# A change to a kernel

A Trainium2 kernel in raw Bass. Each change is traced through the code before it is run; then its result is given, and at the end why.

## The inputs

The reference program's inputs, by name, type and shape:

~~~text
x: float32 [32, 128, 256]
ctx_1024: float32 [32, 128, 256]
g_xattn: float32 [1]
g_ffn: float32 [1]
L0_xattn_Wi: float32 [256, 256]
L0_xattn_bi: float32 [256]
L0_xattn_Wg: float32 [256, 256]
L0_xattn_bg: float32 [256]
L0_xattn_A: float32 [256, 256]
L0_xattn_Bm: float32 [256, 256]
L0_xattn_Wo: float32 [256, 256]
L0_xattn_bo: float32 [256]
L0_xattn_decay: float32 [1, 16, 1]
L0_ffn_W1: float32 [1024, 256]
L0_ffn_b1: float32 [1024]
L0_ffn_W2: float32 [256, 1024]
L0_ffn_b2: float32 [256]
~~~

## The kernel

This version passes the check below. Parts that the changes do not touch are left out, as marked.

~~~python
import concourse.bass as bass
from concourse import mybir
from contextlib import ExitStack
def build(nc, x_in, ctx_in, wsq_in, w1_in, w2_in, cols_in, rows_in, out):
    f32 = mybir.dt.float32
    f32r = mybir.dt.float32r
    f16 = mybir.dt.float16
    bf16 = mybir.dt.bfloat16
    i32 = mybir.dt.int32
    ALU = mybir.AluOpType
    ACT = mybir.ActivationFunctionType
    AX = mybir.AxisListType
    P = 128
    NC, _, TILES, D = x_in.shape
    K = D // P
    B = ctx_in.shape[3]
    T = ctx_in.shape[4]
    N = B * T
    F = w1_in.shape[2] // P
    PAIRS = F // 2
    LN_EPS, Q_EPS = 1e-5, 1e-5
    STATE_SCALE = 2.0 ** 4
    OUT_SCALE = 2.0 ** 12
    NORM_SCALE = 2.0 ** 10
    WEIGHT_TOP = 2.0 ** 8
    HIDDEN_TOP = 2.0 ** 13
    HIDDEN_BOUND = float(D)
    assert K == 2 and T * B * K <= 512 and TILES * P == N and F % 2 == 0 and NC % 2 == 0
    C_BI, C_BG, C_DECAY, C_B1 = 0, K, 2 * K, 3 * K
    C_GX, C_GF = 3 * K + F, 3 * K + F + 1
    NCOLS = 3 * K + F + 2
    WI, WG, BM, WA, WO = range(5)
    ctx = ExitStack()
    with ctx:
        def sb(name, shape, dt=f32):
            return ctx.enter_context(nc.sbuf_tensor(name, shape, dt))
        def sem(name):
            return ctx.enter_context(nc.semaphore(name))
# ... lines 39 to 45 left out
        wo_hi, wo_lo = sb("wo_hi", [P, K, D], f16), sb("wo_lo", [P, K, D], f16)
        w1_raw, w2_raw = sb("w1_raw", [P, K, F * P]), sb("w2_raw", [P, F, D])
        w1_q, w2_q = sb("w1_q", [P, K, F * P], bf16), sb("w2_q", [P, F, D], bf16)
# ... lines 49 to 52 left out
        bo_g, b2_g = sb("bo_g", [P, D]), sb("b2_g", [P, D])
        b1_s = sb("b1_s", [P, F])
        ident = sb("ident", [P, P])
        ones = sb("ones", [P, P])
        idle = sb("idle", [P, D], bf16)
        minus_half, eps = sb("minus_half", [P, TILES]), sb("eps", [P, TILES])
# ... lines 59 to 67 left out
        gate_sc = sb("gate_sc", [P, 2])
# ... lines 69 to 73 left out
        x_res = sb("x_res", [P, 2, TILES, D])
# ... lines 75 to 88 left out
        state = sb("state", [P, 2, K, N])
        m_hi, m_lo = sb("m_hi", [P, K, B], f16), sb("m_lo", [P, K, B], f16)
        m_all = sb("m_all", [P, K, B])
        s_hi, s_lo = sb("s_hi", [P, K, N], f16), sb("s_lo", [P, K, N], f16)
        x1 = sb("x1", [P, 2, TILES, D])
        st2, mv2 = sb("st2", [P, TILES, 6]), sb("mv2", [P, TILES, 2])
        ve2, rs2 = sb("ve2", [P, TILES]), sb("rs2", [P, TILES])
        xh2 = sb("xh2", [P, TILES, D])
        xt_hi = sb("xt_hi", [P, 2, K, N], f16)
        xt_lo = sb("xt_lo", [P, 2, K, N], f16)
        hid = sb("hid", [P, 2, 2, N])
        h_hi, h_lo = sb("h_hi", [P, F, N], f16), sb("h_lo", [P, F, N], f16)
        y = sb("y", [P, 2, TILES, D])
        def bank(name):
            return ctx.enter_context(nc.psum_tensor(name, [P, 512], f32))
        pre_ps = [bank("pre_ps0"), bank("pre_ps1")]
        ret_ps, inp_ps = bank("ret_ps"), bank("inp_ps")
        hid_ps = [bank("hid_ps0"), bank("hid_ps1")]
        y_ps, att_ps = bank("y_ps"), bank("att_ps")
        cols_in_s, rows_in_s = sem("cols_in_s"), sem("rows_in_s")
        wsq_in_s = [sem(f"wsq_in{n}") for n in range(5)]
        w1_in_s, w2_in_s = sem("w1_in_s"), sem("w2_in_s")
        x_norm_in = [sem("x_norm_in0"), sem("x_norm_in1")]
        x_res_in = [sem("x_res_in0"), sem("x_res_in1")]
        cx_in = [sem("cx_in0"), sem("cx_in1")]
        stored = [sem("stored0"), sem("stored1")]
# ... lines 115 to 128 left out
        step_sum, state_set = sem("step_sum"), sem("state_set")
        s_hi_set, s_lo_set = sem("s_hi_set"), sem("s_lo_set")
        att_sum, x1_set = sem("att_sum"), sem("x1_set")
        bo_added = [sem("bo_added0"), sem("bo_added1")]
        b2_added = [sem("b2_added0"), sem("b2_added1")]
        stats2, mean2, vare2, rstd2, xh2_set = (sem(n) for n in ("stats2", "mean2", "vare2", "rstd2", "xh2_set"))
        xh2_t, xt_hi_set, xt_lo_set = sem("xh2_t"), sem("xt_hi_set"), sem("xt_lo_set")
        hid_sum, hid_set, h_hi_set, h_lo_set = sem("hid_sum"), sem("hid_set"), sem("h_hi_set"), sem("h_lo_set")
        y_sum, y_set = sem("y_sum"), sem("y_set")
        def number(q):
            return 2 * q[0] + q[1] if isinstance(q[0], int) else q[0] * 2 + q[1]
        def plus(q, d):
            return (q[0], q[1] + d)
        def upto(q, per=1, k=None):
            return number(q) * per + (per if k is None else k)
        def landed(q):
            return q[0] * 16 + (q[1] // 2 + 1) * 16
        def exists(q):
            return not isinstance(q[0], int) or 0 <= q[1] < NC
        HEAD, TAIL = 4, 4
        BODIES = NC + 2
        TURNS = (BODIES - HEAD - TAIL) // 2
        def run(eng, body):
            for n in range(HEAD):
                body((0, n))
            with eng.Fori(0, TURNS) as i:
                for u in range(2):
                    body((i, HEAD + u))
            for n in range(BODIES - TAIL, BODIES):
                body((0, n))
        def stages(c):
            if not isinstance(c[0], int):
                return plus(c, 2), plus(c, 1), c, plus(c, -1), plus(c, -2)
            return tuple(plus(c, d) if exists(plus(c, d)) else None for d in (2, 1, 0, -1, -2))
        TERNARY_AT = {(0, 5): (0,), (0, 6): (1,), (0, 7): (2,), (1, 0): (3,), (1, 1): (4,), (1, 3): (5,),
                      (1, 5): (6,), (1, 7): (7,)}
        HIDDEN_SLOTS = (0, 1, 2, 4)
        def quarter(w, n):
            size = F * D // QUARTERS
            return w[:, :, :].rearrange("p k n -> p (k n)")[:, n * size:(n + 1) * size]
        def below_of(n):
            size = F * D // QUARTERS
            return below[:, n * size:(n + 1) * size]
        def step_cols(j):
            return slice(j * B, (j + 1) * B)
        QUARTERS = 4
        PREP = ["zero", "keep", "mx", "mx_t", "mx_d", "bound", "top", "inv", "s_a", "sc", "a_lo", "bm_lo", "aw_lo", "gates_out",
# ... lines 176 to 178 left out
        PPREP = ["wi", "wg", "wo_scaled", "wo"] + [f"below{n}" for n in range(2 * QUARTERS)]
        pdone = {name: n + 1 for n, name in enumerate(PPREP)}
        APREP = ["gates", "wi", "wg", "a", "bm", "aw", "sums", "wo"]
# ... lines 182 to 185 left out
        def _(sp):
            def load_norm(q):
                if exists(plus(q, -2)):
                    sp.wait_ge(xh1_set, upto(plus(q, -2)))
                    sp.wait_ge(squared, upto(plus(q, -2)))
                sp.dma_start(x_norm[:, q[1] % 2, :, :], x_in[number(q)]).then_inc(x_norm_in[q[1] % 2], 16)
                sp.dma_start(cx[:, q[1] % 2, :, :, :], ctx_in[number(q)]).then_inc(cx_in[q[1] % 2], 16)
            load_norm((0, 0))
            for n in (WA, WG, BM):
                sp.dma_start(wsq[n][:, :, :], wsq_in[n]).then_inc(wsq_in_s[n], 16)
            load_norm((0, 1))
            sp.dma_start(rows[:, :, :], rows_in).then_inc(rows_in_s, 16)
            sp.dma_start(w1_raw[:, :, :], w1_in).then_inc(w1_in_s, 16)
            sp.dma_start(w2_raw[:, :, :], w2_in).then_inc(w2_in_s, 16)
            def store(q):
                sp.wait_ge(y_set, upto(q))
                sp.dma_start(out[number(q)], y[:, q[1] % 2, :, :]).then_inc(stored[q[1] % 2], 16)
            def body(c):
                norm, project, chain, attend, ffn = stages(c)
                if norm:
                    load_norm(norm)
                if chain:
                    if exists(plus(chain, -2)):
                        sp.wait_ge(x1_set, upto(plus(chain, -2)))
                    sp.dma_start(x_res[:, c[1] % 2, :, :], x_in[number(chain)]).then_inc(x_res_in[c[1] % 2], 16)
                if exists(plus(c, -3)):
                    store(plus(c, -3))
            run(sp, body)
            store((0, NC - 1))
            for par in range(2):
                sp.wait_ge(stored[par], NC // 2 * 16)
        @block.gpsimd
        def _(pool):
            nc.gpsimd.memset(idle[:, :], 0.0).then_inc(idle_set, 1)
            nc.gpsimd.memset(ident[:, :], 0.0).then_inc(const_set, 1)
            nc.gpsimd.memset(ones[:, :], 1.0).then_inc(const_set, 1)
            nc.gpsimd.memset(minus_half[:, :], -0.5)
            nc.gpsimd.memset(eps[:, :], LN_EPS).then_inc(const_set, 1)
            nc.gpsimd.memset(state[:, 1, :, N - B:N], 0.0).then_inc(const_set, 1)
            pool.wait_ge(const_set, 4)
            nc.gpsimd.affine_select(out=ident[:, :], in_=ident[:, :], compare_op=ALU.not_equal, fill=1.0,
                                    base=0, pattern=[[-1, P]], channel_multiplier=1).then_inc(const_set, 1)
            def rstd1_of(q):
                pool.wait_ge(mean1, upto(q))
                nc.gpsimd.tensor_tensor(ve1[:, :], mv1[:, :, 1], eps[:, :], ALU.add).then_inc(vare1, 1)
                pool.wait_ge(vare1, upto(q))
                if exists(plus(q, -1)):
                    pool.wait_ge(xh1_set, upto(plus(q, -1)))
                nc.gpsimd.tensor_tensor(rs1[:, :], ve1[:, :], minus_half[:, :], ALU.pow).then_inc(rstd1, 1)
            def low(name, whole, high, part):
                pool.wait_ge(act_prep, adone[name])
                high = high[:, :, :] if high.dtype == f16 else high[:, :, :].bitcast(f32)
                nc.gpsimd.tensor_tensor(part[:, :, :], whole[:, :, :], high, ALU.subtract).then_inc(pool_prep, 1)
            rstd1_of((0, 0))
            low("wi", wsq[WI], wi_hi, wi_lo)
            low("wg", wsq[WG], wg_hi, wg_lo)
            rstd1_of((0, 1))
            pool.wait_ge(dve_prep, done["sc"])
            nc.gpsimd.tensor_scalar(wo_scaled[:, :, :], wsq[WO][:, :, :], S_WO, None, ALU.mult).then_inc(pool_prep, 1)
            pool.wait_ge(pool_prep, pdone["wo_scaled"])
            def find_below(lo, hi):
                pool.wait_ge(dve_prep, done["thr_n"])
                for n in range(lo, hi):
                    w, piece = n // QUARTERS, n % QUARTERS
                    nc.gpsimd.tensor_scalar(below_of(n), quarter((w1_raw, w2_raw)[w], piece), thr_n[:, w:w + 1],
                                            None, ALU.is_lt).then_inc(pool_prep, 1)
            def body(c):
                norm, project, chain, attend, ffn = stages(c)
                if norm:
                    rstd1_of(norm)
                if isinstance(c[0], int) and c[1] == 0:
                    low("wo", wo_scaled, wo_hi, wo_lo)
                    find_below(0, 6)
                if isinstance(c[0], int) and c[1] == 1:
                    find_below(6, 8)
                if attend:
                    if chain:
                        pool.wait_ge(x_res_in[chain[1] % 2], landed(chain))
                    pool.wait_ge(mean2, upto(attend))
                    nc.gpsimd.tensor_tensor(ve2[:, :], mv2[:, :, 1], eps[:, :], ALU.add).then_inc(vare2, 1)
                    pool.wait_ge(vare2, upto(attend))
                    nc.gpsimd.tensor_tensor(rs2[:, :], ve2[:, :], minus_half[:, :], ALU.pow).then_inc(rstd2, 1)
                    pool.wait_ge(const_set, 5)
                    pool.wait_ge(xh2_set, upto(attend))
                    pool.dma_start(x1[:, attend[1] % 2, :, :], b2_g[:, :].unsqueeze(1).to_broadcast([P, TILES, D]),
                                   accum_op=ALU.add).then_inc(b2_added[attend[1] % 2], 16)
                if chain:
                    if isinstance(c[0], int) and c[1] == 0:
                        pool.wait_ge(dve_prep, done["gates_out"])
                    if not attend:
                        pool.wait_ge(x_res_in[chain[1] % 2], landed(chain))
                    pool.dma_start(x_res[:, chain[1] % 2, :, :], bo_g[:, :].unsqueeze(1).to_broadcast([P, TILES, D]),
                                   accum_op=ALU.add).then_inc(bo_added[chain[1] % 2], 16)
            run(pool, body)
        @block.scalar
        def _(act):
            act.dma_start(wsq[WI][:, :, :], wsq_in[WI]).then_inc(wsq_in_s[WI], 16)
            act.dma_start(cols[:, :], cols_in).then_inc(cols_in_s, 16)
            act.dma_start(wsq[WO][:, :, :], wsq_in[WO]).then_inc(wsq_in_s[WO], 16)
            act.wait_ge(const_set, 4)
            nc.scalar.activation(unused[:, :], ones[:, 0:1], ACT.Sigmoid)
            act.wait_ge(cols_in_s, 16)
            nc.scalar.activation(gates[:, :], cols[:, C_GX:C_GX + 2], ACT.Tanh).then_inc(act_prep, 1)
            def square(q):
                act.wait_ge(cx_in[q[1] % 2], landed(q))
                if exists(plus(q, -1)):
                    act.wait_ge(r_set, upto(plus(q, -1)))
                nc.scalar.activation(cx2[:, :, :, :], cx[:, q[1] % 2, :, :, :], ACT.Square).then_inc(squared, 1)
            square((0, 0))
            act.wait_ge(wsq_in_s[WI], 16)
            nc.scalar.copy(wi_hi[:, :, :], wsq[WI][:, :, :]).then_inc(act_prep, 1)
            act.wait_ge(wsq_in_s[WG], 16)
            nc.scalar.copy(wg_hi[:, :, :], wsq[WG][:, :, :]).then_inc(act_prep, 1)
            def ret_high(q):
                act.wait_ge(ret_set, upto(q))
                nc.scalar.copy(ret_hi[:, :, :], ret[:, :, :]).then_inc(ret_hi_set, 1)
            def inp_out(q):
                act.wait_ge(inp_sum, upto(q))
                for m in range(K):
                    last = nc.scalar.activation(inp[:, m, :], inp_ps[:, m * N:(m + 1) * N], ACT.Identity,
                                                bias=cols[:, C_BI + m:C_BI + m + 1])
                last.then_inc(inp_set, 1)
                act.wait_ge(inp_set, upto(q))
                nc.scalar.copy(inp_hi[:, :, :], inp[:, :, :]).then_inc(inp_hi_set, 1)
            def gate_out(q):
                act.wait_ge(gate_sum, upto(q))
                for m in range(K):
                    last = nc.scalar.activation(gate[:, q[1] % 2, m, :], ret_ps[:, m * N:(m + 1) * N], ACT.Sigmoid,
                                                bias=cols[:, C_BG + m:C_BG + m + 1])
                last.then_inc(gate_set, 1)
            def rest_high(q):
                act.wait_ge(rest_set, upto(q))
                nc.scalar.copy(rest_hi[:, :, :], rest[:, :, :]).then_inc(rest_hi_set, 1)
            def state_high(q):
                act.wait_ge(state_set, upto(q, T))
                nc.scalar.mul(s_hi[:, :, :], state[:, q[1] % 2, :, :], OUT_SCALE).then_inc(s_hi_set, 1)
            def normed_high(q):
                act.wait_ge(xh2_t, upto(q))
                nc.scalar.mul(xt_hi[:, q[1] % 2, :, :], att_ps[:, :].rearrange("p (k n) -> p k n", k=K), NORM_SCALE).then_inc(xt_hi_set, 1)
            def hidden(q, p):
                act.wait_ge(hid_sum, upto(q, PAIRS, p + 1))
                if p >= 2:
                    act.wait_ge(h_lo_set, upto(q, PAIRS, p - 1))
                elif exists(plus(q, -1)):
                    act.wait_ge(h_lo_set, upto(plus(q, -1), PAIRS, PAIRS + p - 1))
                for u in range(2):
                    last = nc.scalar.activation(hid[:, p % 2, u, :], hid_ps[p % 2][:, u * N:(u + 1) * N], ACT.Relu,
                                                bias=b1_s[:, 2 * p + u:2 * p + u + 1])
                last.then_inc(hid_set, 1)
            def hidden_high(q, p):
                act.wait_ge(hid_set, upto(q, PAIRS, p + 1))
                nc.scalar.copy(h_hi[:, 2 * p:2 * p + 2, :], hid[:, p % 2, :, :]).then_inc(h_hi_set, 1)
            def tanh_step(q, j):
                act.wait_ge(step_sum, upto(q, T, j + 1))
                nc.scalar.activation(state[:, q[1] % 2, :, step_cols(j)],
                                     pre_ps[q[1] % 2][:, :].rearrange("p (k n) -> p k n", k=K)[:, :, step_cols(j)],
                                     ACT.Tanh, scale=I_CH).then_inc(state_set, 1)
            def half_sum(n):
                w = (w1_raw[:, :, :].rearrange("p k n -> p (k n)") if n < 2 else
                     w2_raw[:, :, :].rearrange("p f n -> p (f n)"))
                act.wait_ge(w1_in_s if n < 2 else w2_in_s, 16)
                size = F * D // 2
                return nc.scalar.activation(w_abs[:, n, :], w[:, n % 2 * size:(n % 2 + 1) * size], ACT.Abs,
                                            accum_out=gsum[:, n:n + 1])
            def scaled_high(high, weight, by):
                act.wait_ge(wsq_in_s[weight], 16)
                nc.scalar.mul(high[:, :, :], wsq[weight][:, :, :], by).then_inc(act_prep, 1)
            ret_high((0, 0))
            square((0, 1))
            act.wait_ge(dve_prep, done["s_a"])
            scaled_high(a_hi, WA, S_A)
            inp_out((0, 0))
            act.wait_ge(dve_prep, done["sc"])
            scaled_high(bm_hi, BM, S_CH)
            scaled_high(aw_hi, WA, S_CH)
            gate_out((0, 0))
            rest_high((0, 0))
            half_sum(0)
            half_sum(1)
            def body(c):
                norm, project, chain, attend, ffn = stages(c)
                peeled = c[1] if isinstance(c[0], int) else None
                if attend:
                    state_high(attend)
                for j in range(T):
                    if chain:
                        tanh_step(chain, j)
                    if j == 1 and project:
                        ret_high(project)
                    if j in HIDDEN_SLOTS and ffn:
                        hidden(ffn, HIDDEN_SLOTS.index(j))
                        hidden_high(ffn, HIDDEN_SLOTS.index(j))
                    if j == 3 and project:
                        inp_out(project)
                    if j == 5:
                        if project:
                            gate_out(project)
                        if norm:
                            square(norm)
                    if j == 6:
                        if project:
                            rest_high(project)
                        if attend:
                            normed_high(attend)
                    if peeled == 0:
                        if j == 0:
                            half_sum(2)
                        if j == 1:
                            half_sum(3).then_inc(act_prep, 1)
                        if j == 2:
                            scaled_high(wo_hi, WO, S_WO)
                    for n in TERNARY_AT.get((peeled, j - 1) if j else (None if peeled is None else peeled - 1, T - 1), ()):
                        if n < QUARTERS:
                            act.wait_ge(dve_prep, done[f"sign{n}"])
                            nc.scalar.mul(quarter(w1_q, n), quarter(w1_raw, n), S_W1).then_inc(act_prep, 1)
            run(act, body)
        @block.vector
        def _(dve):
            def prep(name, ins):
                ins.then_inc(dve_prep, 1)
                dve.wait_ge(dve_prep, done[name])
            def norm_stats(q):
                dve.wait_ge(x_norm_in[q[1] % 2], landed(q))
                for t in range(TILES):
                    last = nc.vector.bn_stats(st1[:, t, :], x_norm[:, q[1] % 2, t, :])
                last.then_inc(stats1, 1)
                dve.wait_ge(stats1, upto(q))
            def norm_mean(q):
                for t in range(TILES):
                    last = nc.vector.bn_aggr(mv1[:, t, :], st1[:, t, :])
                last.then_inc(mean1, 1)
# ... lines 417 to 424 left out
            def scan(q):
# ... lines 426 to 433 left out
                nc.vector.tensor_tensor_scan(r[:, :, :, :].rearrange("p k b t -> p (k b t)"),
                                             keep[:, :, :, :].rearrange("p k b t -> p (k b t)"),
                                             cx2[:, :, :, :].rearrange("p k b t -> p (k b t)"),
                                             0.0, ALU.mult, ALU.add).then_inc(r_set, 1)
            def retain(q):
                dve.wait_ge(xh1_t, upto(q))
                dve.wait_ge(r_set, upto(q))
                nc.vector.tensor_tensor(ret[:, :, :].rearrange("p k (t b) -> p k t b", t=T),
                                        ret_ps[:, :].rearrange("p (k t b) -> p k t b", k=K, t=T),
                                        r[:, :, :, :].rearrange("p k b t -> p k t b"), ALU.mult).then_inc(ret_set, 1)
            def ret_low(q):
                dve.wait_ge(ret_hi_set, upto(q))
                nc.vector.tensor_tensor(ret_lo[:, :, :], ret[:, :, :], ret_hi[:, :, :].bitcast(f32),
                                        ALU.subtract).then_inc(ret_lo_set, 1)
            def inp_low(q):
                dve.wait_ge(inp_hi_set, upto(q))
                nc.vector.tensor_tensor(inp_lo[:, :, :], inp[:, :, :], inp_hi[:, :, :].bitcast(f32),
                                        ALU.subtract).then_inc(inp_lo_set, 1)
            def rest_all(q):
                dve.wait_ge(gate_set, upto(q))
                nc.vector.scalar_tensor_tensor(out=rest[:, :, :], in0=gate[:, q[1] % 2, :, :], scalar=1.0,
                                               in1=inp[:, :, :], op0=ALU.subtract, op1=ALU.mult,
                                               reverse0=True).then_inc(rest_set, 1)
            def rest_low(q):
                dve.wait_ge(rest_hi_set, upto(q))
                nc.vector.tensor_tensor(rest_lo[:, :, :], rest[:, :, :], rest_hi[:, :, :].bitcast(f32),
                                        ALU.subtract).then_inc(rest_lo_set, 1)
# ... lines 461 to 479 left out
            def state_low(q):
                dve.wait_ge(s_hi_set, upto(q))
                nc.vector.scalar_tensor_tensor(out=s_lo[:, :, :], in0=state[:, q[1] % 2, :, :], scalar=OUT_SCALE,
                                               in1=s_hi[:, :, :], op0=ALU.mult, op1=ALU.subtract).then_inc(s_lo_set, 1)
            def residual(q):
                par = q[1] % 2
                dve.wait_ge(bo_added[par], landed(q))
                dve.wait_ge(att_sum, upto(q))
                nc.vector.scalar_tensor_tensor(out=x1[:, par, :, :], in0=att_ps[:, :].rearrange("p (t d) -> p t d", t=TILES),
                                               scalar=gate_sc[:, 0:1], in1=x_res[:, par, :, :],
                                               op0=ALU.mult, op1=ALU.add).then_inc(x1_set, 1)
            def x1_stats(q):
                dve.wait_ge(x1_set, upto(q))
                for t in range(TILES):
                    last = nc.vector.bn_stats(st2[:, t, :], x1[:, q[1] % 2, t, :])
                last.then_inc(stats2, 1)
                dve.wait_ge(stats2, upto(q))
            def x1_mean(q):
                for t in range(TILES):
                    last = nc.vector.bn_aggr(mv2[:, t, :], st2[:, t, :])
                last.then_inc(mean2, 1)
            def x1_apply(q):
                dve.wait_ge(rstd2, upto(q))
                for t in range(TILES):
                    last = nc.vector.tensor_scalar(xh2[:, t, :], x1[:, q[1] % 2, t, :], mv2[:, t, 0:1], rs2[:, t:t + 1],
                                                   ALU.subtract, ALU.mult)
                last.then_inc(xh2_set, 1)
            def normed_low(q):
                dve.wait_ge(xt_hi_set, upto(q))
                nc.vector.scalar_tensor_tensor(out=xt_lo[:, q[1] % 2, :, :], in0=att_ps[:, :].rearrange("p (k n) -> p k n", k=K),
                                               scalar=NORM_SCALE, in1=xt_hi[:, q[1] % 2, :, :],
                                               op0=ALU.mult, op1=ALU.subtract).then_inc(xt_lo_set, 1)
            def hidden_low(q, p):
                dve.wait_ge(h_hi_set, upto(q, PAIRS, p + 1))
                nc.vector.tensor_tensor(h_lo[:, 2 * p:2 * p + 2, :], hid[:, p % 2, :, :],
                                        h_hi[:, 2 * p:2 * p + 2, :], ALU.subtract).then_inc(h_lo_set, 1)
            def finish(q):
                dve.wait_ge(b2_added[q[1] % 2], landed(q))
                if exists(plus(q, -2)):
                    dve.wait_ge(stored[q[1] % 2], landed(plus(q, -2)))
                dve.wait_ge(y_sum, upto(q))
                nc.vector.scalar_tensor_tensor(out=y[:, q[1] % 2, :, :], in0=y_ps[:, :].rearrange("p (t d) -> p t d", t=TILES),
                                               scalar=gate_sc[:, 1:2], in1=x1[:, q[1] % 2, :, :],
                                               op0=ALU.mult, op1=ALU.add).then_inc(y_set, 1)
            def scaled_low(name, high, part, weight, by):
                dve.wait_ge(act_prep, adone[name])
                high = high[:, :, :] if high.dtype == f16 else high[:, :, :].bitcast(f32)
                prep(f"{name}_lo", nc.vector.scalar_tensor_tensor(out=part[:, :, :], in0=wsq[weight][:, :, :],
                                                                  scalar=by, in1=high, op0=ALU.mult,
                                                                  op1=ALU.subtract))
            prep("zero", nc.vector.memset(keep[:, :, :, :], 0.0))
            norm_stats((0, 0))
            norm_mean((0, 0))
            dve.wait_ge(cols_in_s, 16)
# ... lines 534 to 579 left out
            def sums_of_partition():
                dve.wait_ge(act_prep, adone["sums"])
                prep("gpart", nc.vector.tensor_reduce(gpart[:, :], gsum[:, :].rearrange("p (w h) -> p w h", w=2),
                                                                  AX.X, ALU.add))
            def threshold():
                dve.wait_ge(pe_prep, 3)
                prep("gmean", nc.vector.tensor_scalar(thr[:, :], y_ps[:, 0:2], 1.0 / (F * P * D), Q_EPS,
                                                      ALU.mult, ALU.add))
                prep("thr", nc.vector.tensor_scalar(thr[:, :], thr[:, :], 0.5, None, ALU.mult))
                prep("thr_n", nc.vector.tensor_scalar(thr_n[:, :], thr[:, :], -1.0, None, ALU.mult))
            def ternary(n):
                w, piece = n // QUARTERS, n % QUARTERS
                raw = quarter((w1_raw, w2_raw)[w], piece)
                dve.wait_ge(pool_prep, pdone[f"below{n}"])
                prep(f"sign{n}", nc.vector.scalar_tensor_tensor(out=quarter((w1_raw, w2_q)[w], piece), in0=raw,
                                                                scalar=thr[:, w:w + 1], in1=below_of(n),
                                                                op0=ALU.is_gt, op1=ALU.subtract))
            def body(c):
                norm, project, chain, attend, ffn = stages(c)
                peeled = c[1] if isinstance(c[0], int) else None
                for j in range(T):
# ... lines 601 to 641 left out
                        if norm:
                            scan(norm)
                    if j == 7:
                        if project:
                            rest_low(project)
                        if attend:
                            normed_low(attend)
                        if ffn:
                            finish(ffn)
                    if peeled == 0:
                        if j == 2:
                            sums_of_partition()
                        if j == 3:
                            threshold()
                    for n in TERNARY_AT.get((peeled, j), ()):
                        ternary(n)
            run(dve, body)
        @block.tensor
        def _(pe):
            def parts(out_of, w_hi, w_lo, v_hi, v_lo, start=True, stop=True, blocks=range(K)):
                for m in blocks:
                    cut = slice(m * P, (m + 1) * P)
                    terms = [(w, v, k) for k in range(K) for w, v in ((w_hi, v_hi), (w_hi, v_lo), (w_lo, v_hi))]
                    for n, (w, v, k) in enumerate(terms):
                        last = nc.tensor.matmul(out_of(m), w[:, k, cut], v[:, k, :],
                                                start=start and n == 0 and (m == 0 or stop),
                                                stop=stop and n == len(terms) - 1,
                                                skip_group_check=not stop or not start)
                return last
            def normed_t(q):
                pe.wait_ge(xh1_set, upto(q))
                for t in range(TILES):
                    for k in range(K):
# ... lines 675 to 677 left out
            def inp_product(q):
                pe.wait_ge(ret_lo_set, upto(q))
                parts(lambda m: inp_ps[:, m * N:(m + 1) * N], wi_hi, wi_lo, ret_hi, ret_lo).then_inc(inp_sum, 1)
            def gate_product(q):
                pe.wait_ge(inp_lo_set, upto(q))
                parts(lambda m: ret_ps[:, m * N:(m + 1) * N], wg_hi, wg_lo, inp_hi, inp_lo).then_inc(gate_sum, 1)
            def from_inp(q, m):
                if m == 0 and exists(plus(q, -2)):
                    pe.wait_ge(state_set, upto(plus(q, -2), T))
                parts(lambda m: pre_ps[q[1] % 2][:, m * N:(m + 1) * N], bm_hi, bm_lo, inp_hi, inp_lo,
                      start=True, stop=False, blocks=(m,))
            def from_rest(q):
                pe.wait_ge(rest_lo_set, upto(q))
                parts(lambda m: pre_ps[q[1] % 2][:, m * N:(m + 1) * N], aw_hi, aw_lo, rest_hi, rest_lo,
                      start=False, stop=False)
            def step(q, j):
                pe.wait_ge(m_hi_set, upto(q, T, j + 1))
                for m in range(K):
                    for k in range(K):
# ... lines 697 to 717 left out
            def x1_t(q):
                pe.wait_ge(xh2_set, upto(q))
                for t in range(TILES):
                    for k in range(K):
                        last = nc.tensor.transpose(att_ps[:, k * N + t * P:k * N + (t + 1) * P],
                                                   xh2[:, t, k * P:(k + 1) * P], ident[:, :])
                last.then_inc(xh2_t, 1)
            def hidden_product(q, p):
                if p == 0:
                    pe.wait_ge(xt_lo_set, upto(q))
                if p >= 2:
                    pe.wait_ge(hid_set, upto(q, PAIRS, p - 1))
                elif exists(plus(q, -1)):
                    pe.wait_ge(hid_set, upto(plus(q, -1), PAIRS, PAIRS + p - 1))
                par = q[1] % 2
                for u in range(2):
                    cut = slice((2 * p + u) * P, (2 * p + u + 1) * P)
                    terms = [(v, k) for k in range(K) for v in (xt_hi, xt_lo)]
                    for n, (v, k) in enumerate(terms):
                        last = nc.tensor.matmul(hid_ps[p % 2][:, u * N:(u + 1) * N], w1_q[:, k, cut], v[:, par, k, :],
                                                start=n == 0, stop=n == len(terms) - 1)
                last.then_inc(hid_sum, 1)
            def y_product(q, f):
                if f == 0 and exists(plus(q, -1)):
                    pe.wait_ge(y_set, upto(plus(q, -1)))
                pe.wait_ge(h_lo_set, upto(q, PAIRS, f // 2 + 1))
                for t in range(TILES):
                    for h in (h_hi, h_lo):
                        last = nc.tensor.matmul(y_ps[:, t * D:(t + 1) * D], h[:, f, t * P:(t + 1) * P], w2_q[:, f, :],
                                                start=f == 0 and t == 0 and h is h_hi,
                                                stop=f == F - 1 and h is h_lo, skip_group_check=True)
                if f == F - 1:
                    last.then_inc(y_sum, 1)
            def keep_warm(n):
                for _ in range(n):
                    nc.tensor.matmul(hid_ps[1][:, 0:D], idle[:, 0:P], idle[:, :], start=True, stop=True)
            WARM = {"start": 38, "mx": 6, "top": 4, "inp": 16, "bm": 8}
            WARM_STEP = (6, 4)
            pe.wait_ge(idle_set, 1)
            keep_warm(WARM["start"])
            pe.wait_ge(const_set, 5)
            normed_t((0, 0))
            pe.wait_ge(dve_prep, done["mx"])
            nc.tensor.transpose(att_ps[0:3, 0:P], mx[:, :], ident[:, :]).then_inc(pe_prep, 1)
            keep_warm(WARM["mx"])
            pe.wait_ge(dve_prep, done["mx_d"])
            nc.tensor.matmul(y_ps[:, 0:3], ones[0:3, :], mx_d[:, :], start=True, stop=True).then_inc(pe_prep, 1)
            keep_warm(WARM["top"])
            pe.wait_ge(pool_prep, pdone["wi"])
            inp_product((0, 0))
            keep_warm(WARM["inp"])
            pe.wait_ge(pool_prep, pdone["wg"])
            gate_product((0, 0))
            pe.wait_ge(dve_prep, done["bm_lo"])
            from_inp((0, 0), 0)
            from_inp((0, 0), 1)
            keep_warm(WARM["bm"])
            pe.wait_ge(dve_prep, done["aw_lo"])
            from_rest((0, 0))
            def body(c):
                norm, project, chain, attend, ffn = stages(c)
                peeled = c[1] if isinstance(c[0], int) else None
                for j in range(T):
                    if chain:
                        step(chain, j)
                    if ffn and j < PAIRS:
                        if peeled == 2 and j == 0:
                            pe.wait_ge(act_prep, adone[f"w1_q{QUARTERS - 1}"])
                        hidden_product(ffn, j)
                    if j == 0 and project:
                        normed_t(project)
                    if j < TILES and attend:
                        if peeled == 1 and j == 0:
                            pe.wait_ge(pool_prep, pdone["wo"])
                        output_product(attend, j)
                    if j == 2 and project:
                        inp_product(project)
                    if j == 4 and project:
                        gate_product(project)
                    if ffn:
                        if peeled == 2 and j == 3:
                            pe.wait_ge(dve_prep, done[f"sign{2 * QUARTERS - 1}"])
                        for f in {3: (0, 1), 4: (2,), 5: (3, 4, 5), 6: (6, 7)}.get(j, ()):
                            y_product(ffn, f)
                    if j == 5 and attend:
                        x1_t(attend)
                    if project:
                        if j == 6:
                            from_inp(project, 0)
                        if j == 7:
                            from_inp(project, 1)
                            from_rest(project)
                    if peeled == 0 and j == 2:
                        pe.wait_ge(dve_prep, done["gpart"])
                        nc.tensor.matmul(y_ps[:, 0:2], ones[:, :], gpart[:, :], start=True,
                                         stop=True).then_inc(pe_prep, 1)
                    if peeled in (0, 1):
                        keep_warm(WARM_STEP[peeled])
            run(pe, body)
def kernel(x, ctx_1024, g_xattn, g_ffn, L0_xattn_Wi, L0_xattn_bi, L0_xattn_Wg, L0_xattn_bg, L0_xattn_A,
           L0_xattn_Bm, L0_xattn_Wo, L0_xattn_bo, L0_xattn_decay, L0_ffn_W1, L0_ffn_b1, L0_ffn_W2, L0_ffn_b2):
    import numpy as np
    import concourse.bacc as bacc
    from concourse.bass_utils import run_bass_kernel_spmd
    P, T = 128, 8
    x, ctx = np.asarray(x), np.asarray(ctx_1024)
    B, S, D = x.shape
    NC, K, TILES = S // T, D // P, T * B // P
    STEPS = T // TILES
    def lhs_t(w):
        t = np.asarray(w).T
        return np.ascontiguousarray(t.reshape(t.shape[0] // P, P, t.shape[1]).transpose(1, 0, 2))
    def column(v):
        return np.asarray(v).reshape(-1, P).T
    decay = np.repeat(np.asarray(L0_xattn_decay).reshape(-1), D // L0_xattn_decay.shape[1])
    gates = np.broadcast_to(np.concatenate([np.asarray(g_xattn), np.asarray(g_ffn)])[None, :], (P, 2))
    arrays = {
        "x_in": x.reshape(B, NC, TILES, STEPS, D).transpose(1, 3, 0, 2, 4).reshape(NC, P, TILES, D),
        "ctx_in": ctx.reshape(B, NC, T, K, P).transpose(1, 4, 3, 0, 2),
        "wsq_in": np.stack([lhs_t(w) for w in (L0_xattn_Wi, L0_xattn_Wg, L0_xattn_Bm, L0_xattn_A, L0_xattn_Wo)]),
        "w1_in": lhs_t(L0_ffn_W1),
        "w2_in": lhs_t(L0_ffn_W2),
        "cols_in": np.concatenate([column(L0_xattn_bi), column(L0_xattn_bg), column(decay), column(L0_ffn_b1), gates],
                                  axis=1),
        "rows_in": np.broadcast_to(np.stack([np.asarray(L0_xattn_bo), np.asarray(L0_ffn_b2)])[None], (P, 2, D)),
    }
    nc = bacc.Bacc("TRN2", target_bir_lowering=False, num_devices=1)
    arrays = {n: np.ascontiguousarray(a) for n, a in arrays.items()}
    args = [nc.dram_tensor(n, a.shape, mybir.dt.from_np(a.dtype), kind="ExternalInput").ap() for n, a in arrays.items()]
    args.append(nc.dram_tensor("y_out", (NC, P, TILES, D), mybir.dt.float32, kind="ExternalOutput").ap())
    build(nc, *args)
    result = run_bass_kernel_spmd(nc, [arrays], core_ids=[0]).results[0]["y_out"]
    return np.ascontiguousarray(result.reshape(NC, STEPS, B, TILES, D).transpose(2, 0, 3, 1, 4).reshape(B, S, D))
~~~

## The check

Each version is built for the chip and then run in the instruction-level simulator with its race detector on. The run must end, and the outputs must be finite and agree with the reference within bounds. A version can fail by a data race, a semaphore race, a deadlock, NaN or inf, wrong values, a read of memory that it has not written, or a refusal by the build. The simulator fills memory that was never written with NaN and refuses most reads of bytes that still belong to an earlier tile.

## Change 1, to the kernel above

~~~diff
--- before.py
+++ after.py
@@ -99,6 +99,7 @@
         hid = sb("hid", [P, 2, 2, N])
         h_hi, h_lo = sb("h_hi", [P, F, N], f16), sb("h_lo", [P, F, N], f16)
         y = sb("y", [P, 2, TILES, D])
+        end_hi, end_lo = sb("end_hi", [P, F, N], f16), sb("end_lo", [P, F, N], f16)
         def bank(name):
             return ctx.enter_context(nc.psum_tensor(name, [P, 512], f32))
         pre_ps = [bank("pre_ps0"), bank("pre_ps1")]
@@ -135,6 +136,12 @@
         xh2_t, xt_hi_set, xt_lo_set = sem("xh2_t"), sem("xt_hi_set"), sem("xt_lo_set")
         hid_sum, hid_set, h_hi_set, h_lo_set = sem("hid_sum"), sem("hid_set"), sem("h_hi_set"), sem("h_lo_set")
         y_sum, y_set = sem("y_sum"), sem("y_set")
+        end_s_hi, end_s_lo, end_att, end_x1 = (sem(n) for n in ("end_s_hi", "end_s_lo", "end_att", "end_x1"))
+        end_stats, end_mean, end_vare, end_rstd = (sem(n) for n in ("end_stats", "end_mean", "end_vare", "end_rstd"))
+        end_xh, end_t, end_xt_hi, end_xt_lo = (sem(n) for n in ("end_xh", "end_t", "end_xt_hi", "end_xt_lo"))
+        end_hid_sum, end_hid, end_h_hi, end_h_lo = (sem(n) for n in ("end_hid_sum", "end_hid", "end_h_hi", "end_h_lo"))
+        end_y_sum, end_y, end_stored = sem("end_y_sum"), sem("end_y"), sem("end_stored")
+        end_b2 = [sem("end_b2_0"), sem("end_b2_1")]
         def number(q):
             return 2 * q[0] + q[1] if isinstance(q[0], int) else q[0] * 2 + q[1]
         def plus(q, d):
@@ -154,7 +161,7 @@
             with eng.Fori(0, TURNS) as i:
                 for u in range(2):
                     body((i, HEAD + u))
-            for n in range(BODIES - TAIL, BODIES):
+            for n in range(BODIES - TAIL, NC):
                 body((0, n))
         def stages(c):
             if not isinstance(c[0], int):
@@ -163,6 +170,11 @@
         TERNARY_AT = {(0, 5): (0,), (0, 6): (1,), (0, 7): (2,), (1, 0): (3,), (1, 1): (4,), (1, 3): (5,),
                       (1, 5): (6,), (1, 7): (7,)}
         HIDDEN_SLOTS = (0, 1, 2, 4)
+        LAST, NEXT = (0, NC - 1), (0, NC - 2)
+        PAR = (NC - 1) % 2
+        END_ATT, END_T, END_Y = (ret_ps, att_ps), (inp_ps, pre_ps[1 - PAR]), (inp_ps, ret_ps)
+        def rows_of(t):
+            return slice(t * P, (t + 1) * P)
         def quarter(w, n):
             size = F * D // QUARTERS
             return w[:, :, :].rearrange("p k n -> p (k n)")[:, n * size:(n + 1) * size]
@@ -211,9 +223,14 @@
                 if exists(plus(c, -3)):
                     store(plus(c, -3))
             run(sp, body)
-            store((0, NC - 1))
-            for par in range(2):
-                sp.wait_ge(stored[par], NC // 2 * 16)
+            store((0, NC - 3))
+            store(NEXT)
+            for t in range(TILES):
+                sp.wait_ge(end_y, t + 1)
+                sp.dma_start(out[number(LAST)][:, t, :], y[:, PAR, t, :]).then_inc(end_stored, 16)
+            sp.wait_ge(stored[1 - PAR], NC // 2 * 16)
+            sp.wait_ge(stored[PAR], (NC // 2 - 1) * 16)
+            sp.wait_ge(end_stored, TILES * 16)
         @block.gpsimd
         def _(pool):
             nc.gpsimd.memset(idle[:, :], 0.0).then_inc(idle_set, 1)
@@ -277,6 +294,14 @@
                     pool.dma_start(x_res[:, chain[1] % 2, :, :], bo_g[:, :].unsqueeze(1).to_broadcast([P, TILES, D]),
                                    accum_op=ALU.add).then_inc(bo_added[chain[1] % 2], 16)
             run(pool, body)
+            for t in range(TILES):
+                pool.wait_ge(end_mean, t + 1)
+                nc.gpsimd.tensor_tensor(ve2[:, t:t + 1], mv2[:, t, 1:2], eps[:, t:t + 1], ALU.add).then_inc(end_vare, 1)
+                pool.wait_ge(end_vare, t + 1)
+                nc.gpsimd.tensor_tensor(rs2[:, t:t + 1], ve2[:, t:t + 1], minus_half[:, t:t + 1],
+                                        ALU.pow).then_inc(end_rstd, 1)
+                pool.wait_ge(end_xh, t + 1)
+                pool.dma_start(x1[:, PAR, t, :], b2_g[:, :], accum_op=ALU.add).then_inc(end_b2[t], 16)
         @block.scalar
         def _(act):
             act.dma_start(wsq[WI][:, :, :], wsq_in[WI]).then_inc(wsq_in_s[WI], 16)
@@ -362,6 +387,27 @@
             rest_high((0, 0))
             half_sum(0)
             half_sum(1)
+            def end_state_high(t):
+                act.wait_ge(state_set, upto(LAST, T, (t + 1) * (T // TILES)))
+                nc.scalar.mul(s_hi[:, :, rows_of(t)], state[:, PAR, :, rows_of(t)], OUT_SCALE).then_inc(end_s_hi, 1)
+            def end_normed_high(t):
+                act.wait_ge(end_t, t + 1)
+                nc.scalar.mul(xt_hi[:, PAR, :, rows_of(t)], END_T[t][:, 0:K * P].rearrange("p (k n) -> p k n", k=K),
+                              NORM_SCALE).then_inc(end_xt_hi, 1)
+            def end_hidden(t, h):
+                act.wait_ge(end_hid_sum, 2 * t + h + 1)
+                if t == 0:
+                    act.wait_ge(h_lo_set, upto(NEXT, PAIRS, PAIRS - 1 + h))
+                else:
+                    act.wait_ge(end_h_lo, h + 1)
+                whole = hid[:, h, :, :].rearrange("p u n -> p (u n)")
+                for u in range(4):
+                    last = nc.scalar.activation(whole[:, u * P:(u + 1) * P], hid_ps[h][:, u * P:(u + 1) * P], ACT.Relu,
+                                                bias=b1_s[:, 4 * h + u:4 * h + u + 1])
+                last.then_inc(end_hid, 1)
+                act.wait_ge(end_hid, 2 * t + h + 1)
+                nc.scalar.copy(end_hi[:, 4 * h:4 * h + 4, rows_of(t)],
+                               whole.rearrange("p (u n) -> p u n", u=4)).then_inc(end_h_hi, 1)
             def body(c):
                 norm, project, chain, attend, ffn = stages(c)
                 peeled = c[1] if isinstance(c[0], int) else None
@@ -375,6 +421,8 @@
                     if j in HIDDEN_SLOTS and ffn:
                         hidden(ffn, HIDDEN_SLOTS.index(j))
                         hidden_high(ffn, HIDDEN_SLOTS.index(j))
+                    if j == T // TILES and peeled == NC - 1:
+                        end_state_high(0)
                     if j == 3 and project:
                         inp_out(project)
                     if j == 5:
@@ -399,6 +447,19 @@
                             act.wait_ge(dve_prep, done[f"sign{n}"])
                             nc.scalar.mul(quarter(w1_q, n), quarter(w1_raw, n), S_W1).then_inc(act_prep, 1)
             run(act, body)
+            end_state_high(1)
+            for p in (0, 1):
+                hidden(NEXT, p)
+                hidden_high(NEXT, p)
+            end_normed_high(0)
+            for p in (2, 3):
+                hidden(NEXT, p)
+                hidden_high(NEXT, p)
+            end_hidden(0, 0)
+            end_normed_high(1)
+            end_hidden(0, 1)
+            end_hidden(1, 0)
+            end_hidden(1, 1)
         @block.vector
         def _(dve):
             def prep(name, ins):
@@ -521,6 +582,43 @@
                 nc.vector.scalar_tensor_tensor(out=y[:, q[1] % 2, :, :], in0=y_ps[:, :].rearrange("p (t d) -> p t d", t=TILES),
                                                scalar=gate_sc[:, 1:2], in1=x1[:, q[1] % 2, :, :],
                                                op0=ALU.mult, op1=ALU.add).then_inc(y_set, 1)
+            def end_state_low(t):
+                dve.wait_ge(end_s_hi, t + 1)
+                nc.vector.scalar_tensor_tensor(out=s_lo[:, :, rows_of(t)], in0=state[:, PAR, :, rows_of(t)],
+                                               scalar=OUT_SCALE, in1=s_hi[:, :, rows_of(t)],
+                                               op0=ALU.mult, op1=ALU.subtract).then_inc(end_s_lo, 1)
+            def end_residual(t):
+                dve.wait_ge(bo_added[PAR], landed(LAST))
+                dve.wait_ge(y_set, upto((0, NC - 3)))
+                dve.wait_ge(end_att, t + 1)
+                nc.vector.scalar_tensor_tensor(out=x1[:, PAR, t, :], in0=END_ATT[t][:, 0:D], scalar=gate_sc[:, 0:1],
+                                               in1=x_res[:, PAR, t, :], op0=ALU.mult, op1=ALU.add).then_inc(end_x1, 1)
+                dve.wait_ge(end_x1, t + 1)
+                nc.vector.bn_stats(st2[:, t, :], x1[:, PAR, t, :]).then_inc(end_stats, 1)
+                dve.wait_ge(end_stats, t + 1)
+                nc.vector.bn_aggr(mv2[:, t, :], st2[:, t, :]).then_inc(end_mean, 1)
+            def end_apply(t):
+                dve.wait_ge(end_rstd, t + 1)
+                dve.wait_ge(xh2_t, upto(NEXT))
+                nc.vector.tensor_scalar(xh2[:, t, :], x1[:, PAR, t, :], mv2[:, t, 0:1], rs2[:, t:t + 1],
+                                        ALU.subtract, ALU.mult).then_inc(end_xh, 1)
+            def end_normed_low(t):
+                dve.wait_ge(end_xt_hi, t + 1)
+                nc.vector.scalar_tensor_tensor(out=xt_lo[:, PAR, :, rows_of(t)],
+                                               in0=END_T[t][:, 0:K * P].rearrange("p (k n) -> p k n", k=K),
+                                               scalar=NORM_SCALE, in1=xt_hi[:, PAR, :, rows_of(t)],
+                                               op0=ALU.mult, op1=ALU.subtract).then_inc(end_xt_lo, 1)
+            def end_hidden_low(t, h):
+                dve.wait_ge(end_h_hi, 2 * t + h + 1)
+                nc.vector.tensor_tensor(end_lo[:, 4 * h:4 * h + 4, rows_of(t)],
+                                        hid[:, h, :, :].rearrange("p u n -> p (u n)").rearrange("p (u n) -> p u n", u=4),
+                                        end_hi[:, 4 * h:4 * h + 4, rows_of(t)], ALU.subtract).then_inc(end_h_lo, 1)
+            def end_finish(t):
+                dve.wait_ge(end_b2[t], 16)
+                dve.wait_ge(stored[PAR], (NC // 2 - 1) * 16)
+                dve.wait_ge(end_y_sum, t + 1)
+                nc.vector.scalar_tensor_tensor(out=y[:, PAR, t, :], in0=END_Y[t][:, 0:D], scalar=gate_sc[:, 1:2],
+                                               in1=x1[:, PAR, t, :], op0=ALU.mult, op1=ALU.add).then_inc(end_y, 1)
             def scaled_low(name, high, part, weight, by):
                 dve.wait_ge(act_prep, adone[name])
                 high = high[:, :, :] if high.dtype == f16 else high[:, :, :].bitcast(f32)
@@ -648,6 +746,11 @@
                             normed_low(attend)
                         if ffn:
                             finish(ffn)
+                    if peeled == NC - 1:
+                        if j == 5:
+                            end_state_low(0)
+                        if j == 7:
+                            end_residual(0)
                     if peeled == 0:
                         if j == 2:
                             sums_of_partition()
@@ -656,6 +759,23 @@
                     for n in TERNARY_AT.get((peeled, j), ()):
                         ternary(n)
             run(dve, body)
+            end_state_low(1)
+            end_apply(0)
+            hidden_low(NEXT, 0)
+            end_residual(1)
+            hidden_low(NEXT, 1)
+            end_normed_low(0)
+            end_apply(1)
+            hidden_low(NEXT, 2)
+            hidden_low(NEXT, 3)
+            end_hidden_low(0, 0)
+            end_normed_low(1)
+            end_hidden_low(0, 1)
+            finish(NEXT)
+            end_hidden_low(1, 0)
+            end_finish(0)
+            end_hidden_low(1, 1)
+            end_finish(1)
         @block.tensor
         def _(pe):
             def parts(out_of, w_hi, w_lo, v_hi, v_lo, start=True, stop=True, blocks=range(K)):
@@ -748,6 +868,43 @@
                                                 stop=f == F - 1 and h is h_lo, skip_group_check=True)
                 if f == F - 1:
                     last.then_inc(y_sum, 1)
+            def end_output(t):
+                pe.wait_ge(end_s_lo, t + 1)
+                if t == 1:
+                    pe.wait_ge(xt_lo_set, upto(NEXT))
+                terms = [(h, w, k) for k in range(K) for h, w in ((s_hi, wo_hi), (s_hi, wo_lo), (s_lo, wo_hi))]
+                for n, (h, w, k) in enumerate(terms):
+                    last = nc.tensor.matmul(END_ATT[t][:, 0:D], h[:, k, rows_of(t)], w[:, k, :],
+                                            start=n == 0, stop=n == len(terms) - 1)
+                last.then_inc(end_att, 1)
+            def end_transpose(t):
+                pe.wait_ge(end_xh, t + 1)
+                for k in range(K):
+                    last = nc.tensor.transpose(END_T[t][:, k * P:(k + 1) * P], xh2[:, t, k * P:(k + 1) * P], ident[:, :])
+                last.then_inc(end_t, 1)
+            def end_hidden_product(t, h):
+                pe.wait_ge(end_xt_lo, t + 1)
+                if t == 0:
+                    pe.wait_ge(hid_set, upto(NEXT, PAIRS, PAIRS - 1 + h))
+                else:
+                    pe.wait_ge(end_hid, h + 1)
+                for u in range(4):
+                    terms = [(v, k) for k in range(K) for v in (xt_hi, xt_lo)]
+                    for n, (v, k) in enumerate(terms):
+                        last = nc.tensor.matmul(hid_ps[h][:, u * P:(u + 1) * P],
+                                                w1_q[:, k, (4 * h + u) * P:(4 * h + u + 1) * P], v[:, PAR, k, rows_of(t)],
+                                                start=n == 0, stop=n == len(terms) - 1)
+                last.then_inc(end_hid_sum, 1)
+            def end_y_product(t, h):
+                if t == 1:
+                    pe.wait_ge(end_x1, 1)
+                pe.wait_ge(end_h_lo, 2 * t + h + 1)
+                for f in range(4 * h, 4 * h + 4):
+                    for part in (end_hi, end_lo):
+                        last = nc.tensor.matmul(END_Y[t][:, 0:D], part[:, f, rows_of(t)], w2_q[:, f, :],
+                                                start=f == 0 and part is end_hi, stop=f == F - 1 and part is end_lo)
+                if h == 1:
+                    last.then_inc(end_y_sum, 1)
             def keep_warm(n):
                 for _ in range(n):
                     nc.tensor.matmul(hid_ps[1][:, 0:D], idle[:, 0:P], idle[:, :], start=True, stop=True)
@@ -801,6 +958,8 @@
                             y_product(ffn, f)
                     if j == 5 and attend:
                         x1_t(attend)
+                    if j == 6 and peeled == NC - 1:
+                        end_output(0)
                     if project:
                         if j == 6:
                             from_inp(project, 0)
@@ -814,6 +973,27 @@
                     if peeled in (0, 1):
                         keep_warm(WARM_STEP[peeled])
             run(pe, body)
+            hidden_product(NEXT, 0)
+            hidden_product(NEXT, 1)
+            end_output(1)
+            hidden_product(NEXT, 2)
+            end_transpose(0)
+            hidden_product(NEXT, 3)
+            y_product(NEXT, 0)
+            y_product(NEXT, 1)
+            end_hidden_product(0, 0)
+            end_transpose(1)
+            y_product(NEXT, 2)
+            y_product(NEXT, 3)
+            end_hidden_product(0, 1)
+            for f in range(4, F):
+                y_product(NEXT, f)
+            end_hidden_product(1, 0)
+            end_y_product(0, 0)
+            end_hidden_product(1, 1)
+            end_y_product(0, 1)
+            end_y_product(1, 0)
+            end_y_product(1, 1)
 def kernel(x, ctx_1024, g_xattn, g_ffn, L0_xattn_Wi, L0_xattn_bi, L0_xattn_Wg, L0_xattn_bg, L0_xattn_A,
            L0_xattn_Bm, L0_xattn_Wo, L0_xattn_bo, L0_xattn_decay, L0_ffn_W1, L0_ffn_b1, L0_ffn_W2, L0_ffn_b2):
     import numpy as np
~~~

### Trace

1. Hunks in order.
 - Buffers: adds `end_hi`, `end_lo`, f16 `[P, F, N]`.
 - Semaphores: adds the `end_*` set, with `end_b2` as a pair.
 - `run`: the tail now ends at body NC-1, so bodies NC and NC+1 are gone.
 - Constants: `LAST`, `NEXT`, `PAR`, the bank tuples `END_ATT`, `END_T`, `END_Y`, and `rows_of`.
 - SP: stores NC-3 and NC-2, then two per-tile stores on `end_stored`.
 - Pool: per-tile `ve2`/`rs2` and an accumulating DMA into `x1`.
 - ACT: `end_state_high(0)` at j=4 of body NC-1, then an epilogue.
 - DVE: `end_state_low(0)` at j=5, `end_residual(0)` at j=7, then an epilogue.
 - PE: `end_output(0)` at j=6, then an epilogue.

2. Sizes. The code fixes K=2, so D=256 and N is at most 256. Two-entry tuples and `end_b2` fit TILES=2, giving N=256, B=32, T/TILES=4. `HIDDEN_SLOTS` and the y schedule give PAIRS=4, F=8. NC is even, so PAR=1. New SBUF is 8*256*2 = 4 KiB twice; the total cannot be formed, and growth is small.

3. Which work was removed? Body NC-1 holds chain NC-1, attend NC-2, ffn NC-3. Dropped are attend NC-1, ffn NC-2, ffn NC-1 and stores NC-3 onward. `hidden(NEXT, p)`, `y_product(NEXT, f)`, `finish(NEXT)` restore ffn NC-2; the `end_*` functions cover LAST. Body NC-1 of SP still stores NC-4. Parity 0 gets NC/2 stores and parity 1 gets NC/2-1, matching both final waits. `end_stored` is awaited only at 32, the complete total of its two DMAs.

4. Is `s_hi` overwritten while attend NC-2 still needs it? `end_state_high(0)` follows `tanh_step(LAST, 4)`, which waits `step_sum` for step 4. PE issues that step after `output_product(NEXT, 0)` and `(NEXT, 1)`, and the Trainium skill's TensorE page says matmuls complete in program order. The body of `output_product` is left out; its place at j=0,1 is printed. `state_set` (NC-1)*8+4 covers steps 0..3, which are columns 0..127. The second half waits for all eight steps, and step 7 comes after `end_output(0)` on PE.

5. Can j=4..7 of body NC-1 lock up? ACT j=4 needs step 4 and `hidden_product(NC-3, 3)` from PE j=3. `end_state_low(0)` at DVE j=5 then needs only `end_s_hi` 1. PE j=6 needs `end_s_lo` 1. DVE j=7 needs `end_att` 1, `y_set` from the `finish(NC-3)` just above, and `bo_added[1]`. Pool issues that DMA after `xh2_set` of NEXT, which PE's `x1_t` at j=5 already requires. No cycle appears in printed lines; part of the DVE body is left out.

6. PSUM banks, one at a time.
 - `ret_ps` for `end_output(0)`: its last reader was `gate_out(LAST)`; `rest_all` waits `gate_set`, and PE's `from_rest(LAST)` waits `rest_lo_set` behind that.
 - `att_ps` for `end_output(1)`: `pe.wait_ge(xt_lo_set, upto(NEXT))` covers both ACT's and DVE's reads.
 - `inp_ps` for `end_transpose(0)`: `inp_out(LAST)` precedes `gate_product(LAST)` through `inp_lo_set`.
 - `inp_ps` for `end_y_product(0)`: `end_xt_lo` 1, awaited in `end_hidden_product(0, 0)`, ends both readers.
 - `ret_ps` for `end_y_product(1)`: `pe.wait_ge(end_x1, 1)`.
 - `pre_ps[0]` for `end_transpose(1)`: it last held NEXT. PE passes `x1_t(NEXT)`, downstream of `state_high(NEXT)`, which waits all eight tanhs of NEXT. Whether `step` closes its matmul group with a stop flag is left out; `parts` there skips the group check.

7. `hid_ps` and `hid`. `end_hidden_product(0, h)` waits `hid_set` of NEXT at 3+h, meaning pair 2+h, the last user of bank h. For t=1 it waits `end_hid` h+1, the same half of tile 0. `end_hidden(0, h)` waits `h_lo_set` 3+h, so `hidden_low(NEXT, 2+h)` has read `hid[:, h]`; tile 1 waits `end_h_lo` h+1. Each product fills 4*128 = 512 columns, exactly one bank, with its four groups run one after another, so a start flag clearing the bank's bits hurts no open sum. Bias column 4h+u agrees with weight block 4h+u.

8. Epilogue order, by hand. PE runs N0, N1; ACT's `end_state_high(1)` frees DVE's `end_state_low(1)`; Pool's `end_rstd` 1 frees `end_apply(0)`. `hidden_low(NEXT, 0)` follows ACT N0. PE `end_output(1)` has `end_s_lo` 2, giving DVE `end_residual(1)`. PE N2 needs `hid_set` of pair 0; `end_transpose(0)` needs `end_xh` 1. ACT normalises tile 0, and DVE `end_normed_low(0)` follows. Pool, past `end_xh` 1, reaches `end_mean` 2, so `end_apply(1)` runs.

9. Continuing: ACT N2, N3 need `h_lo` pairs 0, 1, done. PE y0, y1, then product (0,0) with `hid_set` pair 2; transpose 1 has `end_xh` 2; y2, y3; product (0,1) with pair 3. ACT (0,0) needs pair 2's `h_lo`; ACT's tile 1 normalise needs `end_t` 2; ACT (0,1) needs pair 3. DVE lows follow in that order. y4..y7 give `y_sum`, then `finish(NEXT)` with `stored[0]` from NC-4. Products (1,0), (1,1) need `end_hid` 1, 2. The counts 2t+h+1 match the issue order (0,0),(0,1),(1,0),(1,1) on all three engines. Every wait is met.

10. `x1`, `xh2`, statistics. `x1[:, 1]` last held NC-3, whose `finish` is awaited by `y_set`. `end_apply` waits `xh2_t` of NEXT. Pool already waited `xh2_set` of NEXT, so `rs2` and `ve2` are free. The `b2_g` DMA waits `end_xh`, and `end_finish` waits its own `end_b2[t]`, so the accumulate page's warning about unordered writes is met; NEXT's accumulate touches the other parity.

11. Same-engine chains on DVE: `x1` to `bn_stats` waits `end_x1`, `bn_stats` to `bn_aggr` waits `end_stats`, and `end_rstd` implies `end_mean`. ACT's copy waits `end_hid`. Pool waits `end_vare`.

12. Are strided halves a hazard? ACT writes `xt_hi` columns 128..255 for each k while PE may read columns 0..127. The bytes are disjoint, as are `state` columns 0..127 against tanh steps 5..7. An exact comparison sees no overlap.

13. First writes and legality: `end_hi` half h is copied before `end_lo`, and both precede `end_h_lo`, which `end_y_product` awaits. `y_product` already mixes f16 and bf16 operands. DVE takes one PSUM tensor per instruction; Pool and DMA touch none. The y group for tile 0 stays open across product (1,1), which targets another bank.

14. Weighing: no fault found. The riskiest access is `end_transpose(1)` into `pre_ps[0]`, closed by the state waits of NEXT that precede `pe.wait_ge(end_xh, t + 1)`. The remaining doubt is the unseen group flags in `step`. A pass is forecast.

Verdict before the run: it passes the check (chance of passing: 87 in 100).

### Result

The version passed the check. It also gave the right result on a Trainium2 chip.

## Why change 1 passed

A near version failed with a data race:

~~~text
RaceCondition: Single-core race (core 0)
WRITE(x1) without proper synchronization with prior op READ(x1) which is DVE instruction #850, but this WRITE is only synchronized with DVE instructions through #847.
Prior Instruction I-1846 : DVE TensorScalarPtr wait:S[y_sum]>=14 out=[dt.float32@y_set+512:[[1024, 128], [1, 512]]] in=[dt.float32@y_ps_set:[[512, 128], [1, 512]], dt.float32@gate_sc_set+1:[[2, 128], [1, 1]], dt.float32@x1_set+512:[[1024, 128], [1, 512]]] op0=AluOpType.mult reverse0=False op1=AluOpType.add reverse1=False apply_transpose=False is_tensor_scalar_addr=False is_scalar_tensor_tensor=True is_tensor_tensor_scan=False negate_second_output=False  update:S[y_set]++1
[cut]
~~~

From that version to this one:

~~~diff
--- before.py
+++ after.py
@@ -590,4 +590,5 @@
             def end_residual(t):
                 dve.wait_ge(bo_added[PAR], landed(LAST))
+                dve.wait_ge(y_set, upto((0, NC - 3)))
                 dve.wait_ge(end_att, t + 1)
                 nc.vector.scalar_tensor_tensor(out=x1[:, PAR, t, :], in0=END_ATT[t][:, 0:D], scalar=gate_sc[:, 0:1],
~~~

The easiest place to break is `end_residual(0)`, added at j=7 of the last body directly after `finish(ffn)`. Both work on parity 1 of `x1`: `finish` of NC-3 reads it as `in1`, then `end_residual(0)` writes tile 0 of it. The line `dve.wait_ge(y_set, upto((0, NC - 3)))` makes the write follow that read's `update:S[y_set]++1`.

The near version differs by that line alone. Its message names a read by DVE instruction #850, which waits `S[y_sum]>=14` and reads `x1_set+512`. `finish(q)` waits number+1, so 14 means chunk 13, NC is 16, and the offset 512 is parity 1. The printed part of the message does not name the write. It is `end_residual(0)`: the added line stands only in `end_residual`, and the call for tile 1 comes after a wait on `end_x1`, which a DVE instruction later than #850 raises. Its remaining waits do not cover that read: `bo_added` comes from Pool's queue, and `end_att` follows from `end_state_low(0)` at j=5 and from `x1_t(NEXT)`, which waits `xh2_set`. The DVE instructions behind these waits all precede `finish`, and the message puts the cover at #847.

The rule comes from the message: a write after a read on DVE still needs synchronization that covers the read, such as a wait on a semaphore raised by the read itself or by a later compute instruction of that engine. The Vector page supports waits between dependent operations but measures only read-after-write; no chip result for the near version is given.

In the passing kernel `finish` stands too, but where `residual` is called is left out.

The trace in hindsight. The forecast was right. Step 10 decided it: "whose `finish` is awaited by `y_set`" names the line the near version lacks, though step 5 listed that wait only among those that could lock up, and step 14 ranked another access as riskiest.

The counts hold: with NC 16, parity 0 gets 8 stores and parity 1 gets 7, plus two tile stores worth 32.

Step 6, on `pre_ps[0]`, rested on the left-out `step` and `output_product`; step 4 on `output_product`'s unseen body; step 5 on a partly unseen DVE body; step 12 on a guess that the checker compares strided halves exactly. The pass settles these doubts for the simulator, and the right result on the chip shows no harm there in that run.

To carry over. When an added epilogue operation reuses a double-buffered slot right after another operation on the same engine reads it, check for a wait on the semaphore that this reader itself raises; waits reached through other engines may cover only earlier instructions.
